# A change to a kernel

A Trainium2 kernel in Tile for eight cores. Each change is traced through the code before it is run; then its result is given, and at the end why.

## The inputs

From the reference program:

~~~python
kernel_name = 'mk_conv_seq_d1_conv_nchw128_1b53e5'
~~~

The reference program's inputs, by name, type and shape, before any split over the cores:

~~~text
x: bfloat16 [16, 128, 64, 64]
L0_conv_fc1_w: bfloat16 [256, 128]
L0_conv_fc1_b: bfloat16 [256]
L0_conv_dw_w: bfloat16 [256, 1, 3, 3]
L0_conv_dw_b: bfloat16 [256]
L0_conv_in_proj_w: bfloat16 [512, 256]
L0_conv_in_proj_b: bfloat16 [512]
L0_conv_x_proj_w: bfloat16 [2, 48, 256]
L0_conv_dt_proj_w: bfloat16 [2, 256, 16]
L0_conv_dt_proj_b: bfloat16 [2, 256]
L0_conv_A_log: bfloat16 [2, 256, 16]
L0_conv_Ds: bfloat16 [2, 256]
L0_conv_out_norm_w: bfloat16 [256]
L0_conv_out_norm_b: bfloat16 [256]
L0_conv_out_proj_w: bfloat16 [256, 256]
L0_conv_out_proj_b: bfloat16 [256]
L0_conv_norm_w: bfloat16 [256]
L0_conv_norm_b: bfloat16 [256]
L0_conv_fc2_w: bfloat16 [128, 256]
L0_conv_fc2_b: bfloat16 [128]
~~~

## The kernel

This version passes the check below.

~~~python
from contextlib import ExitStack
import concourse.bass as bass
import concourse.tile as tile
from concourse import mybir
from concourse.masks import make_identity
F32 = mybir.dt.float32
BF = mybir.dt.bfloat16
A = mybir.AluOpType
ACT = mybir.ActivationFunctionType
AX = mybir.AxisListType
TC = 128
NT = 32
NU = 16
CH = 512
GC = 16
NG = 128 // GC
def input_shard_spec():
    return {"x": (("core_a", "core_b", "hbm"), None, None, None)}
def kernel(tc, ins, outs):
    nc = tc.nc
    P = 128
    w = {k[len("L0_conv_"):]: v for k, v in ins.items() if k.startswith("L0_conv_")}
    x = ins["x"]
    out_v = outs[0].rearrange("(r b) c h w -> b c r (h w)", b=2)
    with ExitStack() as es:
        es.enter_context(nc.allow_non_contiguous_dma(reason="small parameter loads"))
        es.enter_context(nc.allow_low_precision(reason="bf16 activations"))
        pool = lambda name, bufs, space=None: es.enter_context(
            tc.tile_pool(name=name, bufs=bufs, **({"space": space} if space else {})))
        cst = pool("cst", 1)
        wk = pool("wk", 2)
        mn = pool("mn", 2)
        dr = pool("dr", 1, bass.MemoryType.DRAM)
        psA = pool("psA", 2, bass.MemoryType.PSUM)
        psY = pool("psY", 1, bass.MemoryType.PSUM)
        psF = pool("psF", 3, bass.MemoryType.PSUM)
        def ps():
            return psF.tile([P, CH], F32, name="psf")
        def big(name, shape=(P, 2, CH)):
            return wk.tile(list(shape), BF, name=name, tag="big", bufs=8)
        def small(name, shape=(P, CH)):
            return wk.tile(list(shape), BF, name=name, tag="small", bufs=4)
        uD = [dr.tile([8, P, TC], BF, name=f"uD{t}") for t in range(NT)]
        dtD = [dr.tile([8, P, TC], BF, name=f"dtD{t}") for t in range(NT)]
        bcD = [dr.tile([4, 2, 16, TC], BF, name=f"bcD{t}") for t in range(NT)]
        yD = [dr.tile([P, 8, TC], BF, name=f"yD{t}") for t in range(NU)]
        xiD = [dr.tile([P, 2, CH], BF, name=f"xiD{f}") for f in range(NU)]
        zD = [dr.tile([P, 2, CH], BF, name=f"zD{f}") for f in range(NU)]
        live = {}
        def a_load(f):
            xt = big("xt", (P, 2, 2, 256))
            rows = []
            for sl, lb in ((0, f), (1, NT - 1 - f)):
                r0, r1 = max(0, 2 * lb - 1), min(64, 2 * lb + 3)
                rows.append((r0 - (2 * lb - 1), r1 - r0))
                nc.sync.dma_start(out=xt[:, sl, :, 0:(r1 - r0) * 64],
                                  in_=x[:, :, r0:r1, :].rearrange("b c h w -> c b (h w)"))
            live["xt", f] = (xt, rows)
        s1 = small("s1", (P, 2, P))
        nc.scalar.dma_start(out=s1[:], in_=w["fc1_w"][:, :].rearrange("(h p) c -> p h c", p=P))
        a_load(0)
        ident = cst.tile([P, P], BF, name="ident")
        make_identity(nc, ident[:])
        vecs = [("dw_w", 18), ("fc1_b", 2), ("dw_b", 2), ("in_proj_b", 4), ("dt_proj_b", 4), ("out_norm_w", 2),
                ("out_norm_b", 2), ("out_proj_b", 2), ("norm_w", 2), ("norm_b", 2), ("fc2_b", 1), ("Ds", 4)]
        nv = sum(n for _, n in vecs)
        n1 = sum(n for _, n in vecs[:5])
        vb = cst.tile([P, nv], BF, name="vb")
        vf = cst.tile([P, nv], F32, name="vf")
        col = {}
        o = 0
        for name, n in vecs:
            col[name] = o
            o += n
        def load_vecs(part):
            for i, (name, n) in enumerate(part):
                o = col[name]
                if name == "dw_w":
                    nc.sync.dma_start(out=vb[:, o:o + n].rearrange("p (h t) -> p h t", h=2),
                                      in_=w["dw_w"][:, :, :, :].rearrange("(h p) o y x -> p h (o y x)", p=P))
                    continue
                src = w[name][:].rearrange("(h p) -> p h", p=P) if len(w[name].shape) == 1 else \
                    w[name][:, :].rearrange("k (h p) -> p (k h)", p=P)
                nc.sync.dma_start(out=vb[:, o:o + n], in_=src)
        load_vecs(vecs[:5])
        nc.vector.tensor_copy(vf[:, 0:n1], vb[:, 0:n1])
        def vec(name, i=0):
            return vf[:, col[name] + i:col[name] + i + 1]
        def transposed(dst, src_ap, rows, copy=nc.scalar.copy):
            p0 = ps()
            nc.tensor.matmul(p0[:, 0:rows], src_ap, ident[0:rows, 0:rows], start=True, stop=True)
            copy(dst, p0[:, 0:rows])
        stg = big("stg", (P, 4, 256))
        nc.sync.dma_start(out=stg[:], in_=w["in_proj_w"][:, :].rearrange("(h p) c -> p h c", p=P))
        s2 = small("s2", (48, 2, 256))
        nc.sync.dma_start(out=s2[:], in_=w["x_proj_w"][:, :, :].rearrange("k d c -> d k c"))
        s3 = small("s3", (P, 2, 2, 16))
        nc.sync.dma_start(out=s3[:], in_=w["dt_proj_w"][:, :, :].rearrange("k (h p) r -> p k h r", p=P))
        al = small("al", (P, P))
        for s in range(8):
            k, h = s // 4, s % 2
            nc.sync.dma_start(out=al[s * 16:(s + 1) * 16, :],
                              in_=w["A_log"][k, h * P:(h + 1) * P, :].rearrange("(c g) n -> c (g n)", g=8))
        pads = [cst.tile([P, 2, 2, 2, 4, 66], BF, name=f"pad{i}") for i in range(1)]
        for t in pads:
            nc.vector.memset(t[:], 0.0)
        fc1T = cst.tile([P, 256], BF, name="fc1T")
        for h in range(2):
            transposed(fc1T[:, h * P:(h + 1) * P], s1[:, h, :], P, nc.vector.tensor_copy)
        diag = cst.tile([P, 2, 9, P], BF, name="diag")
        for h in range(2):
            for t in range(9):
                i = col["dw_w"] + h * 9 + t
                nc.vector.tensor_scalar(diag[:, h, t, :], ident[:], vf[:, i:i + 1], None, A.mult)
        inT = cst.tile([P, 2, 512], BF, name="inT")
        for o in range(4):
            for ci in range(2):
                transposed(inT[:, ci, o * P:(o + 1) * P], stg[:, o, ci * P:(ci + 1) * P], P,
                           nc.scalar.copy if ci else nc.vector.tensor_copy)
        xpT = cst.tile([P, 2, 2, P], BF, name="xpT")
        nc.gpsimd.memset(xpT[:], 0.0)
        for k in range(2):
            for ci in range(2):
                transposed(xpT[:, k, ci, 0:48], s2[:, k, ci * P:(ci + 1) * P], 48, nc.vector.tensor_copy)
        dtT = cst.tile([P, 2, 2, P], BF, name="dtT")
        nc.gpsimd.memset(dtT[:], 0.0)
        for k in range(2):
            for h in range(2):
                p0 = ps()
                nc.tensor.matmul(p0[0:16, 0:P], s3[:, k, h, :], ident[:], start=True, stop=True)
                nc.vector.tensor_copy(dtT[0:16, k, h, :], p0[0:16, 0:P])
        def a_fc1(f, sl):
            pad = pads[0]
            xt, rows = live["xt", f]
            d0, nr = rows[sl]
            for h in range(2):
                p0 = ps()
                pv = p0[:, 0:2 * nr * 64]
                nc.tensor.matmul(pv, fc1T[:, h * P:(h + 1) * P], xt[:, sl, :, 0:nr * 64], start=True, stop=True)
                if d0 > 0:
                    nc.vector.memset(pad[:, h, sl, :, 0:d0, :], 0.0)
                if d0 + nr < 4:
                    nc.vector.memset(pad[:, h, sl, :, d0 + nr:4, :], 0.0)
                if nr == 4:
                    nc.scalar.activation(pad[:, h, sl, :, :, 1:65].rearrange("p b r c -> p (b r) c"),
                                         pv.rearrange("p (r c) -> p r c", c=64), ACT.Identity, bias=vec("fc1_b", h))
                else:
                    for b in range(2):
                        nc.scalar.activation(pad[:, h, sl, b, d0:d0 + nr, 1:65],
                                             pv.rearrange("p (b r c) -> p b r c", b=2, c=64)[:, b],
                                             ACT.Identity, bias=vec("fc1_b", h))
        def a_conv(f):
            pad = pads[0]
            banks = live["conv", f] = []
            for h in range(2):
                p0 = ps()
                for t in range(9):
                    dy, dx = t // 3, t % 3
                    nc.tensor.matmul(p0[:], diag[:, h, t, :],
                                     pad[:, h, :, :, dy:dy + 2, dx:dx + 64].rearrange("p s b r c -> p (s b) r c"),
                                     start=t == 0, stop=t == 8)
                banks.append(p0)
        def a_silu(f):
            h2 = live["h2", f] = big("h2")
            for h, p0 in enumerate(live.pop(("conv", f))):
                nc.scalar.activation(h2[:, h, :], p0[:], ACT.Silu, bias=vec("dw_b", h))
        def b_in(f):
            h2 = live["h2", f]
            xi = live["xi", f] = big("xi")
            zz = big("zz")
            for o in range(4):
                p0 = ps()
                for ci in range(2):
                    nc.tensor.matmul(p0[:], inT[:, ci, o * P:(o + 1) * P], h2[:, ci, :], start=ci == 0, stop=ci == 1)
                nc.scalar.activation((xi if o < 2 else zz)[:, o % 2, :], p0[:], ACT.Silu, bias=vec("in_proj_b", o))
            nc.sync.dma_start(out=xiD[f][:], in_=xi[:])
            nc.sync.dma_start(out=zD[f][:], in_=zz[:])
        def rev(k, ap):
            return ap if k == 0 else ap[:, ::-1]
        def b_xp(f, k):
            xi = live["xi", f]
            p0 = ps()
            for ci in range(2):
                nc.tensor.matmul(p0[:], xpT[:, k, ci, :], rev(k, xi[:, ci, :]), start=ci == 0, stop=ci == 1)
            dbl = live["dbl", f, k] = small("dbl")
            nc.scalar.copy(dbl[:], p0[:])
            for sl, t in ((0, f), (1, NT - 1 - f)):
                nc.sync.dma_start(out=bcD[t][k * 2:k * 2 + 2].rearrange("b a n t -> (a n) b t"),
                                  in_=dbl[16:48, sl * 2 * TC:(sl + 1) * 2 * TC].rearrange("p (b t) -> p b t", b=2))
        def c_dt(f):
            xi = live["xi", f]
            du = wk.tile([P, 2, 2, 8, TC], BF, name="du", tag="huge", bufs=1)
            dt, ut = du[:, 0], du[:, 1]
            for k in range(2):
                dbl = live["dbl", f, k]
                for h in range(2):
                    p1 = ps()
                    nc.tensor.matmul(p1[:], dtT[:, k, h, :], dbl[:], start=True, stop=True)
                    sv = lambda t: t[:, :, k * 4:k * 4 + 4, :].rearrange("p s (b h) t -> p s b h t", h=2)[:, :, :, h, :]
                    nc.scalar.activation(sv(dt), p1[:].rearrange("p (s b t) -> p s b t", s=2, b=2), ACT.Softplus,
                                         bias=vec("dt_proj_b", k * 2 + h))
                    nc.vector.tensor_tensor(sv(ut), sv(dt), rev(k, xi[:, h, :]).rearrange("p (s b t) -> p s b t", s=2, b=2), A.mult)
            for sl, t in ((0, f), (1, NT - 1 - f)):
                nc.sync.dma_start(out=dtD[t][:, :, :].rearrange("s c t -> c s t"), in_=dt[:, sl, :, :])
            live["ut", f] = ut
        def c_store(f):
            ut = live.pop(("ut", f))
            for sl, t in ((0, f), (1, NT - 1 - f)):
                nc.sync.dma_start(out=uD[t][:, :, :].rearrange("s c t -> c s t"), in_=ut[:, sl, :, :])
        def stage_b(f):
            b_in(f)
            b_xp(f, 0)
            b_xp(f, 1)
        a_fc1(0, 0)
        a_fc1(0, 1)
        a_conv(0)
        a_silu(0)
        stage_b(0)
        c_dt(0)
        c_store(0)
        an = wk.tile([P, 8, 16], BF, name="an", bufs=1)
        nc.scalar.activation(an[:].rearrange("p g n -> p (g n)"), al[:], ACT.Exp)
        wa = cst.tile([P, 8, 16, 8, 16], BF, name="wa")
        mask = mn.tile([P, 16, 8, 16], BF, name="mask", tag="ub", bufs=4)
        nc.vector.tensor_scalar(mask[:], ident[:].rearrange("p (s c) -> p c s", c=16).unsqueeze(3).broadcast_to([P, 16, 8, 16]),
                                -1.0, None, A.mult)
        for g in range(8):
            nc.vector.tensor_tensor(wa[:, g, :, :, :], mask[:],
                                    an[:, g, :].unsqueeze(1).unsqueeze(1).broadcast_to([P, 16, 8, 16]), A.mult)
        aT = [cst.tile([P, GC, TC + 1], F32, name=f"aT{i}") for i in range(3)]
        for t in aT:
            nc.gpsimd.memset(t[:, :, 0:1], 0.0)
        cX = [cst.tile([P, 8, TC], BF, name=f"cX{i}") for i in range(2)]
        for t in cX:
            nc.gpsimd.memset(t[:], 0.0)
        HB = [cst.tile([P, P * (TC + 1 + i)], BF, name=f"H{i}") for i in range(2)]
        H = [h[:, 0:P * (TC + 1)].rearrange("p (c t) -> p c t", c=P) for h in HB]
        HL = [HB[1][:, i * P * 65:(i + 1) * P * 65].rearrange("p (c t) -> p c t", c=P) for i in range(2)]
        chunk = {}
        def load_chunk(t):
            dtm = mn.tile([P, 8, TC], BF, name="dtm")
            nc.sync.dma_start(out=dtm[:], in_=dtD[t][:, :, :].rearrange("s (c g) t -> (s c) g t", g=8))
            bp = mn.tile([P, TC], BF, name="bp")
            for s in range(4):
                nc.sync.dma_start(out=bp[s * 32:s * 32 + 32, :],
                                  in_=bcD[t][s, 0, :, :].rearrange("n t -> (n t)").unsqueeze(0).broadcast_to([2, 16 * TC]))
            chunk[t] = (dtm, bp)
        def load_cx(t):
            for s in range(8):
                nc.sync.dma_start(out=cX[t % 2][s * 16:(s + 1) * 16, s, :], in_=bcD[t][s // 2, 1, :, :])
        ubs = {}
        def load_ub(i):
            t, g = divmod(i, NG)
            if t > NT:
                return
            t = min(t, NT - 1)
            ub = ubs[i] = mn.tile([P, GC, TC], BF, name="ub", bufs=4)
            nc.sync.dma_start(
                out=ub[:].rearrange("p c t -> p (c t)"),
                in_=uD[t][:, g * GC:(g + 1) * GC, :].rearrange("s c t -> s (c t)").unsqueeze(1).broadcast_to([8, 16, GC * TC]))
        def group(t, g):
            hc, hp = H[t % 2], H[(t + 1) % 2]
            dtm, bp = chunk[t]
            i = t * NG + g
            ub, at = ubs.pop(i), aT[i % 3]
            for hf in range(2):
                pa = psA.tile([P, 8, TC], F32, name="pa")
                for cg in range(8):
                    nc.tensor.matmul(pa[:, cg, :], wa[:, cg, 2 * g + hf, :, :].rearrange("p s n -> p (s n)"),
                                     dtm[:, cg, :], start=True, stop=True)
                nc.scalar.activation(at[:, hf * 8:hf * 8 + 8, 1:TC + 1], pa[:], ACT.Exp)
            bt = mn.tile([P, GC, TC + 1], BF, name="bt", bufs=3)
            if t == 0:
                nc.gpsimd.memset(bt[:, :, 0:1], 0.0)
            else:
                nc.scalar.copy(bt[:, :, 0:1], hp[:, g * GC:(g + 1) * GC, TC:TC + 1])
            nc.gpsimd.tensor_tensor(bt[:, :, 1:TC + 1], ub[:], bp[:].unsqueeze(1).broadcast_to([P, GC, TC]), A.mult)
            nc.vector.tensor_tensor_scan(hc[:, g * GC:(g + 1) * GC, :].rearrange("p c t -> p (c t)"),
                                         at[:].rearrange("p c t -> p (c t)"), bt[:].rearrange("p c t -> p (c t)"),
                                         0.0, A.mult, A.add)
            load_ub(i + 3)
        def group_half(g, hf):
            t = NT - 1
            dtm, bp = chunk[t]
            i = (t + hf) * NG + g
            ub = ubs.pop(i)
            at = aT[i % 3][:].rearrange("p c t -> p (c t)")[:, 0:GC * 65]
            atv = at.rearrange("p (c t) -> p c t", c=GC)
            nc.gpsimd.memset(atv[:, :, 0:1], 0.0)
            pa = psA.tile([P, GC, 64], F32, name="pa")
            for c in range(GC):
                nc.tensor.matmul(pa[:, c, :], wa[:, c % 8, 2 * g + c // 8, :, :].rearrange("p s n -> p (s n)"),
                                 dtm[:, c % 8, hf * 64:hf * 64 + 64], start=True, stop=True)
            nc.scalar.activation(atv[:, :, 1:65], pa[:], ACT.Exp)
            bt = mn.tile([P, GC, TC + 1], BF, name="bt", bufs=3)
            bt = bt[:].rearrange("p c t -> p (c t)")[:, 0:GC * 65]
            btv = bt.rearrange("p (c t) -> p c t", c=GC)
            nc.scalar.copy(btv[:, :, 0:1], H[0][:, g * GC:(g + 1) * GC, TC:TC + 1] if hf == 0 else
                           HL[0][:, g * GC:(g + 1) * GC, 64:65])
            nc.gpsimd.tensor_tensor(btv[:, :, 1:65], ub[:, :, hf * 64:hf * 64 + 64],
                                    bp[:, hf * 64:hf * 64 + 64].unsqueeze(1).broadcast_to([P, GC, 64]), A.mult)
            nc.vector.tensor_tensor_scan(HL[hf][:, g * GC:(g + 1) * GC, :].rearrange("p c t -> p (c t)"), at, bt, 0.0, A.mult, A.add)
            load_ub(i + 3)
        yts = {}
        def contract(t, hf, i0, i1):
            if i0 == 0:
                yts["p"] = psY.tile([P, 64, 8], F32, name="yp")
            yp, cx = yts["p"], cX[t % 2]
            hc, o = (HL[hf], 1) if t == NT - 1 else (H[t % 2], 1 + hf * 64)
            for i in range(i0, i1):
                n = min(8, 64 - i)
                nc.tensor.matmul(yp[:, i:i + n, :], hc[:, :, o + i],
                                 cx[:, :, hf * 64 + i:hf * 64 + i + n].rearrange("p s t -> p t s"), start=True, stop=True)
        def evac(t, hf):
            if hf == 0:
                yts[t] = mn.tile([P, 8, TC], BF, name="yt", bufs=2)
            yt, yp = yts[t], yts["p"]
            nc.scalar.copy(yt[:, 0:4, hf * 64:hf * 64 + 64], yp[:, :, 0:4].rearrange("p t s -> p s t"))
            o = 64 - hf * 64
            nc.scalar.copy(yt[:, 4:8, o:o + 64][:, :, ::-1], yp[:, :, 4:8].rearrange("p t s -> p s t"))
            if hf == 1 and t < NU:
                nc.sync.dma_start(out=yD[t][:], in_=yt[:])
        ones = cst.tile([P, P], BF, name="ones")
        opT = cst.tile([P, 2, 256], BF, name="opT")
        opbc = cst.tile([P, 2], F32, name="opbc")
        f2W = cst.tile([P, 2, P], BF, name="f2W")
        bfin = cst.tile([P, 1], F32, name="bfin")
        eps = cst.tile([P, 1], F32, name="eps")
        cd = cst.tile([P, P], BF, name="cd")
        co = cst.tile([P, P], BF, name="co")
        ld = cst.tile([P, 2, 2, P], BF, name="ld")
        def back_constants_0():
            load_vecs(vecs[5:])
        def back_constants_1():
            nc.vector.tensor_copy(vf[:, n1:], vb[:, n1:])
            nc.vector.memset(ones[:], 1.0 / 256)
            nc.vector.memset(co[:], -1.0 / 256)
            nc.vector.memset(eps[:], 1e-6)
            nc.vector.tensor_tensor(cd[:], ident[:], ones[:], A.subtract)
            dsum = wk.tile([P, 2], F32, name="dsum")
            ds = col["Ds"]
            nc.vector.tensor_tensor(dsum[:], vf[:, ds:ds + 2], vf[:, ds + 2:ds + 4], A.add)
            for ci in range(2):
                for o in range(2):
                    nc.vector.tensor_scalar(ld[:, ci, o, :], (cd if ci == o else co)[:], dsum[:, ci:ci + 1], None, A.mult)
        def back_constants_2():
            s4 = big("s4", (P, 2, 256))
            nc.sync.dma_start(out=s4[:], in_=w["out_proj_w"][:, :].rearrange("(h p) c -> p h c", p=P))
            for ci in range(2):
                p0 = ps()
                for o in range(2):
                    nc.tensor.matmul(p0[:, o * P:(o + 1) * P], s4[:, o, ci * P:(ci + 1) * P], ident[:], start=True, stop=True)
                mu = wk.tile([P, 1], F32, name="mu")
                nc.vector.tensor_reduce(mu[:], p0[:, 0:256], AX.X, A.add)
                nc.vector.tensor_scalar(mu[:], mu[:], 1.0 / 256, None, A.mult)
                nc.vector.tensor_scalar(opT[:, ci, :], p0[:, 0:256], mu[:], None, A.subtract)
            p0 = ps()
            ob = col["out_proj_b"]
            for h in range(2):
                nc.tensor.matmul(p0[:, 0:1], ones[:], vb[:, ob + h:ob + h + 1], start=h == 0, stop=h == 1)
            mu = wk.tile([P, 1], F32, name="mu")
            nc.vector.tensor_copy(mu[:], p0[:, 0:1])
            nc.vector.tensor_scalar(opbc[:], vf[:, ob:ob + 2], mu[:], None, A.subtract)
            s5 = small("s5", (P, 256))
            nc.sync.dma_start(out=s5[:], in_=w["fc2_w"][:, :])
            f2T = live["f2T"] = small("f2T", (P, 2, P))
            for ci in range(2):
                p0 = ps()
                nc.tensor.matmul(p0[:, 0:P], s5[:, ci * P:(ci + 1) * P], ident[:], start=True, stop=True)
                nc.vector.tensor_copy(f2T[:, ci, :], p0[:, 0:P])
                nc.vector.tensor_scalar(f2W[:, ci, :], p0[:, 0:P], vec("norm_w", ci), None, A.mult)
        def back_constants_3():
            f2T = live["f2T"]
            p0 = ps()
            nb = col["norm_b"]
            for ci in range(2):
                nc.tensor.matmul(p0[:, 0:1], f2T[:, ci, :], vb[:, nb + ci:nb + ci + 1], start=ci == 0, stop=ci == 1)
            nc.vector.tensor_tensor(bfin[:], vec("fc2_b"), p0[:, 0:1], A.add)
        bk = {}
        def rstds(sqs):
            banks, rs = [], []
            for sq in sqs:
                p0 = ps()
                for h in range(2):
                    nc.tensor.matmul(p0[:], ones[:], sq[:, h, :], start=h == 0, stop=h == 1)
                banks.append(p0)
            for p0 in banks:
                nc.scalar.activation(p0[:], p0[:], ACT.Ln, bias=eps[:])
            for p0 in banks:
                r = small("rs")
                nc.scalar.activation(r[:], p0[:], ACT.Exp, scale=-0.5)
                rs.append(r[:].unsqueeze(1).broadcast_to([P, 2, CH]))
            return rs
        def back_load(t):
            f = NT - 1 - t
            yo, xi, zz = big("yo", (P, 8, TC)), big("xi2"), big("zz2")
            nc.sync.dma_start(out=yo[:], in_=yD[f][:])
            nc.sync.dma_start(out=xi[:], in_=xiD[f][:])
            nc.sync.dma_start(out=zz[:], in_=zD[f][:])
            xr = small("xr")
            for sl, lb in ((0, f), (1, t)):
                nc.sync.dma_start(out=xr[:].rearrange("p (s b t) -> p s b t", s=2, b=2)[:, sl],
                                  in_=x[:, :, 2 * lb:2 * lb + 2, :].rearrange("b c h w -> c b (h w)"))
            bk[t] = dict(yo=yo, xi=xi, zz=zz, xr=xr)
        def back_centre(t):
            d = bk[t]
            yt, yo, xi = yts.pop(t), d["yo"], d["xi"]
            sq = d["sq"] = big("sq")
            yc = d["yc"] = big("yc")
            for o in range(2):
                p0 = ps()
                for sl in range(2):
                    n = 0
                    pv = p0[:, sl * 256:sl * 256 + 256]
                    y0, y1 = (yo, yt) if sl == 0 else (yt, yo)
                    for ci in range(2):
                        cw = (cd if ci == o else co)[:]
                        k0 = y0[:, 0:4, :].rearrange("p (b h) t -> p b h t", h=2)[:, :, ci, :]
                        k1 = y1[:, 4:8, :].rearrange("p (b h) t -> p b h t", h=2)[:, ::-1, ci, :]
                        for wt, src in ((cw, k0), (cw, k1), (ld[:, ci, o, :], xi[:, ci, sl * 256:sl * 256 + 256])):
                            nc.tensor.matmul(pv, wt, src, start=n == 0, stop=n == 5)
                            n += 1
                nc.scalar.activation(sq[:, o, :], p0[:], ACT.Square)
                nc.scalar.copy(yc[:, o, :], p0[:])
        def back_norms(t, u):
            d, e = bk.get(t), bk.get(u)
            rs = rstds(([d["sq"]] if d else []) + ([e["sq2"]] if e else []))
            if e:
                nc.vector.tensor_tensor(e["vv"][:], e["vv"][:], rs[-1], A.mult)
            if d:
                yc, zz = d["yc"], d["zz"]
                nc.vector.tensor_tensor(yc[:], yc[:], rs[0], A.mult)
                for h in range(2):
                    nc.vector.tensor_scalar(yc[:, h, :], yc[:, h, :], vec("out_norm_w", h), vec("out_norm_b", h), A.mult, A.add)
                nc.vector.tensor_tensor(zz[:], yc[:], zz[:], A.mult)
        def back_out(t):
            d = bk[t]
            zz = d["zz"]
            vv = d["vv"] = big("vv")
            sq2 = d["sq2"] = big("sq2")
            for o in range(2):
                p0 = ps()
                for ci in range(2):
                    nc.tensor.matmul(p0[:], opT[:, ci, o * P:(o + 1) * P], zz[:, ci, :], start=ci == 0, stop=ci == 1)
                nc.scalar.activation(sq2[:, o, :], p0[:], ACT.Square, bias=opbc[:, o:o + 1])
                nc.scalar.activation(vv[:, o, :], p0[:], ACT.Identity, bias=opbc[:, o:o + 1])
        def back_fin(t):
            d = bk.pop(t)
            f = NT - 1 - t
            p0 = ps()
            nc.tensor.matmul(p0[:], ident[:], d["xr"][:], start=True, stop=False)
            for ci in range(2):
                nc.tensor.matmul(p0[:], f2W[:, ci, :], d["vv"][:, ci, :], start=False, stop=ci == 1)
            mine = small("mine")
            nc.scalar.activation(mine[:], p0[:], ACT.Identity, bias=bfin[:])
            every = wk.tile([P, 8, CH], BF, name="every", tag="huge", bufs=1)
            with tc.collective(replica_groups=[list(range(8))], shared_outs=[every[:]], sems=1) as cc:
                (recv,) = cc.sems
                cc.remote_dma_broadcast_einops(every[:], mine[:], remote_sem=recv, repeat="R p f -> S p R f")
                cc.wait_inc(recv, 16, acquire=[every[:]])
            for sl, lb in ((0, f), (1, t)):
                for b in range(2):
                    o = (sl * 2 + b) * TC
                    nc.sync.dma_start(out=out_v[b, :, :, lb * TC:(lb + 1) * TC], in_=every[:, :, o:o + TC])
        plan = {}
        def at(t, g, fn, *args):
            plan.setdefault((t, g), []).append((fn, args))
        for t, g, fn, *args in (
                (0, 0, a_silu, 1), (0, 0, b_in, 1), (0, 0, a_load, 3), (0, 1, b_xp, 1, 0), (0, 2, b_xp, 1, 1),
                (0, 2, a_fc1, 2, 0), (0, 3, a_fc1, 2, 1), (0, 4, a_conv, 2), (0, 3, c_dt, 1), (0, 3, load_chunk, 1), (0, 4, c_store, 1), (0, 5, a_silu, 2),
                (0, 5, a_fc1, 3, 0), (0, 6, a_fc1, 3, 1), (0, 7, a_conv, 3)):
            at(t, g, fn, *args)
        for t in range(1, NU):
            if t + 2 < NU:
                at(t, 0, a_silu, t + 2)
            if t + 1 < NU:
                at(t, 0, b_in, t + 1)
                at(t, 1, b_xp, t + 1, 0)
                at(t, 2, b_xp, t + 1, 1)
                at(t, 3, c_dt, t + 1)
                at(t, 3, load_chunk, t + 1)
                at(t, 4, c_store, t + 1)
            if t + 3 < NU:
                at(t, 1, a_load, t + 3)
                at(t, 4, a_fc1, t + 3, 0)
                at(t, 5, a_fc1, t + 3, 1)
                at(t, 7, a_conv, t + 3)
        for t in range(NT):
            if NU <= t + 1 < NT:
                at(t, 5, load_chunk, t + 1)
            at(t, 4, load_cx, t)
            if t < NT - 2:
                for g in range(8):
                    hf, j = divmod(g, 4)
                    if j < 3:
                        at(t + 1, g, contract, t, hf, (0, 22, 43)[j], (22, 43, 64)[j])
                    else:
                        at(t + 1, g, evac, t, hf)
            if NU <= t < NT - 2:
                at(t + 1, 6, back_load, t)
                at(t + 2, 0, back_centre, t)
                at(t + 2, 1, back_norms, t, t - 1)
                at(t + 2, 6 - (t == NT - 3), back_out, t)
                at(t + 3, 6, back_fin, t) if t < NT - 3 else None
        T1, T2, T3 = NT - 1, NT - 2, NT - 3
        for t, g, fn, *args in (
                (T1, 0, contract, T2, 0, 0, 32), (T1, 1, contract, T2, 0, 32, 64), (T1, 2, evac, T2, 0),
                (T1, 2, contract, T2, 1, 0, 32), (T1, 2, back_load, T2), (T1, 3, contract, T2, 1, 32, 64), (T1, 4, evac, T2, 1),
                (T1, 5, back_centre, T2), (T1, 6, back_norms, T2, T3), (T1, 7, contract, T1, 0, 0, 64), (T1, 7, back_load, T1),
                (NT, 0, evac, T1, 0), (NT, 0, contract, T1, 1, 0, 64), (NT, 0, back_fin, T3), (NT, 0, evac, T1, 1),
                (NT, 0, back_out, T2), (NT, 1, back_centre, T1), (NT, 1, back_norms, T1, T2),
                (NT, 1, back_fin, T2), (NT, 1, back_out, T1), (NT, 2, back_norms, NT, T1), (NT, 2, back_fin, T1)):
            at(t, g, fn, *args)
        at(11, 3, back_constants_0)
        at(12, 3, back_constants_1)
        at(13, 3, back_constants_2)
        at(14, 3, back_constants_3)
        a_load(1)
        a_fc1(1, 0)
        a_fc1(1, 1)
        a_load(2)
        a_conv(1)
        load_chunk(0)
        load_ub(0)
        load_ub(1)
        load_ub(2)
        E = mybir.EngineType
        with tc.manual_schedule(engines={E.PE, E.Activation, E.DVE, E.Pool}):
            for t in range(NT + 1):
                for g in range(NG):
                    if t < NT - 1:
                        group(t, g)
                    elif t == NT - 1:
                        for k in (2 * g, 2 * g + 1):
                            group_half(k % 8, k // 8)
                    for fn, args in plan.get((t, g), ()):
                        fn(*args)
~~~

## The check

Each version is built for the chip and then run in the instruction-level simulator with its race detector on. The run must end, and the outputs must be finite and agree with the reference within bounds. A version can fail by a data race, a semaphore race, a deadlock, NaN or inf, wrong values, a read of memory that it has not written, or a refusal by the build. The simulator fills memory that was never written with NaN and refuses most reads of bytes that still belong to an earlier tile. Tile gives a tile its slot at its first write; tiles of one tag take their slots in the order in which the code first writes them, while other ready work may be reordered; a deadlock over slots is found when the kernel is built. The race detector takes semaphore waits and drains, with what follows from them, as order. Queue order serves between TensorE's matmuls and transposes, except in the row-tile case below; on another engine it does not order a compute instruction's write after an earlier compute instruction's read, whatever the distance. It also counts as data races, when nothing orders them, two engines on one PSUM bank and 32-partition quadrant, reads included; two matmuls from different row tiles of one tiling mode into one bank and quadrant; and two Pool instructions in which different Q7 cores both read or both write the same 16 partitions, the cores being counted from each operand's start partition. A wait on an engine's compute instruction covers its earlier compute instructions. Most reads of SBUF or PSUM bytes last written under another tensor's name are refused, padding included.

## Change 1, to the kernel above

~~~diff
--- before.py
+++ after.py
@@ -112,23 +112,6 @@
             for t in range(9):
                 i = col["dw_w"] + h * 9 + t
                 nc.vector.tensor_scalar(diag[:, h, t, :], ident[:], vf[:, i:i + 1], None, A.mult)
-        inT = cst.tile([P, 2, 512], BF, name="inT")
-        for o in range(4):
-            for ci in range(2):
-                transposed(inT[:, ci, o * P:(o + 1) * P], stg[:, o, ci * P:(ci + 1) * P], P,
-                           nc.scalar.copy if ci else nc.vector.tensor_copy)
-        xpT = cst.tile([P, 2, 2, P], BF, name="xpT")
-        nc.gpsimd.memset(xpT[:], 0.0)
-        for k in range(2):
-            for ci in range(2):
-                transposed(xpT[:, k, ci, 0:48], s2[:, k, ci * P:(ci + 1) * P], 48, nc.vector.tensor_copy)
-        dtT = cst.tile([P, 2, 2, P], BF, name="dtT")
-        nc.gpsimd.memset(dtT[:], 0.0)
-        for k in range(2):
-            for h in range(2):
-                p0 = ps()
-                nc.tensor.matmul(p0[0:16, 0:P], s3[:, k, h, :], ident[:], start=True, stop=True)
-                nc.vector.tensor_copy(dtT[0:16, k, h, :], p0[0:16, 0:P])
         def a_fc1(f, sl):
             pad = pads[0]
             xt, rows = live["xt", f]
@@ -200,22 +183,37 @@
                     nc.scalar.activation(sv(dt), p1[:].rearrange("p (s b t) -> p s b t", s=2, b=2), ACT.Softplus,
                                          bias=vec("dt_proj_b", k * 2 + h))
                     nc.vector.tensor_tensor(sv(ut), sv(dt), rev(k, xi[:, h, :]).rearrange("p (s b t) -> p s b t", s=2, b=2), A.mult)
-            for sl, t in ((0, f), (1, NT - 1 - f)):
-                nc.sync.dma_start(out=dtD[t][:, :, :].rearrange("s c t -> c s t"), in_=dt[:, sl, :, :])
-            live["ut", f] = ut
+            nc.sync.dma_start(out=dtD[f][:, :, :].rearrange("s c t -> c s t"), in_=dt[:, 0, :, :])
+            live["du", f] = (dt, ut)
         def c_store(f):
-            ut = live.pop(("ut", f))
-            for sl, t in ((0, f), (1, NT - 1 - f)):
-                nc.sync.dma_start(out=uD[t][:, :, :].rearrange("s c t -> c s t"), in_=ut[:, sl, :, :])
-        def stage_b(f):
-            b_in(f)
-            b_xp(f, 0)
-            b_xp(f, 1)
+            dt, ut = live.pop(("du", f))
+            g = NT - 1 - f
+            for dst, src in ((uD[f], ut[:, 0, :, :]), (dtD[g], dt[:, 1, :, :]), (uD[g], ut[:, 1, :, :])):
+                nc.sync.dma_start(out=dst[:, :, :].rearrange("s c t -> c s t"), in_=src)
         a_fc1(0, 0)
         a_fc1(0, 1)
         a_conv(0)
         a_silu(0)
-        stage_b(0)
+        inT = cst.tile([P, 2, 512], BF, name="inT")
+        for o in range(4):
+            for ci in range(2):
+                transposed(inT[:, ci, o * P:(o + 1) * P], stg[:, o, ci * P:(ci + 1) * P], P,
+                           nc.scalar.copy if ci else nc.vector.tensor_copy)
+        b_in(0)
+        xpT = cst.tile([P, 2, 2, P], BF, name="xpT")
+        nc.gpsimd.memset(xpT[:], 0.0)
+        for k in range(2):
+            for ci in range(2):
+                transposed(xpT[:, k, ci, 0:48], s2[:, k, ci * P:(ci + 1) * P], 48, nc.vector.tensor_copy)
+        dtT = cst.tile([P, 2, 2, P], BF, name="dtT")
+        nc.gpsimd.memset(dtT[:], 0.0)
+        for k in range(2):
+            for h in range(2):
+                p0 = ps()
+                nc.tensor.matmul(p0[0:16, 0:P], s3[:, k, h, :], ident[:], start=True, stop=True)
+                nc.vector.tensor_copy(dtT[0:16, k, h, :], p0[0:16, 0:P])
+        b_xp(0, 0)
+        b_xp(0, 1)
         c_dt(0)
         c_store(0)
         an = wk.tile([P, 8, 16], BF, name="an", bufs=1)
@@ -274,7 +272,7 @@
                 nc.gpsimd.memset(bt[:, :, 0:1], 0.0)
             else:
                 nc.scalar.copy(bt[:, :, 0:1], hp[:, g * GC:(g + 1) * GC, TC:TC + 1])
-            nc.gpsimd.tensor_tensor(bt[:, :, 1:TC + 1], ub[:], bp[:].unsqueeze(1).broadcast_to([P, GC, TC]), A.mult)
+            (nc.vector if t == 0 and g < 2 else nc.gpsimd).tensor_tensor(bt[:, :, 1:TC + 1], ub[:], bp[:].unsqueeze(1).broadcast_to([P, GC, TC]), A.mult)
             nc.vector.tensor_tensor_scan(hc[:, g * GC:(g + 1) * GC, :].rearrange("p c t -> p (c t)"),
                                          at[:].rearrange("p c t -> p (c t)"), bt[:].rearrange("p c t -> p (c t)"),
                                          0.0, A.mult, A.add)
@@ -321,7 +319,8 @@
             if hf == 1 and t < NU:
                 nc.sync.dma_start(out=yD[t][:], in_=yt[:])
         ones = cst.tile([P, P], BF, name="ones")
-        opT = cst.tile([P, 2, 256], BF, name="opT")
+        opW = cst.tile([P, 2, 256], BF, name="opW")
+        opB = cst.tile([P, 2, 256], BF, name="opB")
         opbc = cst.tile([P, 2], F32, name="opbc")
         f2W = cst.tile([P, 2, P], BF, name="f2W")
         bfin = cst.tile([P, 1], F32, name="bfin")
@@ -353,7 +352,8 @@
                 mu = wk.tile([P, 1], F32, name="mu")
                 nc.vector.tensor_reduce(mu[:], p0[:, 0:256], AX.X, A.add)
                 nc.vector.tensor_scalar(mu[:], mu[:], 1.0 / 256, None, A.mult)
-                nc.vector.tensor_scalar(opT[:, ci, :], p0[:, 0:256], mu[:], None, A.subtract)
+                nc.vector.tensor_scalar(opW[:, ci, :], p0[:, 0:256], mu[:], vec("out_norm_w", ci), A.subtract, A.mult)
+                nc.vector.tensor_scalar(opB[:, ci, :], p0[:, 0:256], mu[:], vec("out_norm_b", ci), A.subtract, A.mult)
             p0 = ps()
             ob = col["out_proj_b"]
             for h in range(2):
@@ -430,18 +430,17 @@
             if d:
                 yc, zz = d["yc"], d["zz"]
                 nc.vector.tensor_tensor(yc[:], yc[:], rs[0], A.mult)
-                for h in range(2):
-                    nc.vector.tensor_scalar(yc[:, h, :], yc[:, h, :], vec("out_norm_w", h), vec("out_norm_b", h), A.mult, A.add)
-                nc.vector.tensor_tensor(zz[:], yc[:], zz[:], A.mult)
+                nc.vector.tensor_tensor(yc[:], yc[:], zz[:], A.mult)
         def back_out(t):
             d = bk[t]
-            zz = d["zz"]
+            yc, zz = d["yc"], d["zz"]
             vv = d["vv"] = big("vv")
             sq2 = d["sq2"] = big("sq2")
             for o in range(2):
                 p0 = ps()
-                for ci in range(2):
-                    nc.tensor.matmul(p0[:], opT[:, ci, o * P:(o + 1) * P], zz[:, ci, :], start=ci == 0, stop=ci == 1)
+                for i, (wt, src) in enumerate(((opB, zz), (opW, yc))):
+                    for ci in range(2):
+                        nc.tensor.matmul(p0[:], wt[:, ci, o * P:(o + 1) * P], src[:, ci, :], start=i + ci == 0, stop=i + ci == 2)
                 nc.scalar.activation(sq2[:, o, :], p0[:], ACT.Square, bias=opbc[:, o:o + 1])
                 nc.scalar.activation(vv[:, o, :], p0[:], ACT.Identity, bias=opbc[:, o:o + 1])
         def back_fin(t):
@@ -451,17 +450,26 @@
             nc.tensor.matmul(p0[:], ident[:], d["xr"][:], start=True, stop=False)
             for ci in range(2):
                 nc.tensor.matmul(p0[:], f2W[:, ci, :], d["vv"][:, ci, :], start=False, stop=ci == 1)
-            mine = small("mine")
-            nc.scalar.activation(mine[:], p0[:], ACT.Identity, bias=bfin[:])
-            every = wk.tile([P, 8, CH], BF, name="every", tag="huge", bufs=1)
-            with tc.collective(replica_groups=[list(range(8))], shared_outs=[every[:]], sems=1) as cc:
-                (recv,) = cc.sems
-                cc.remote_dma_broadcast_einops(every[:], mine[:], remote_sem=recv, repeat="R p f -> S p R f")
-                cc.wait_inc(recv, 16, acquire=[every[:]])
-            for sl, lb in ((0, f), (1, t)):
-                for b in range(2):
-                    o = (sl * 2 + b) * TC
-                    nc.sync.dma_start(out=out_v[b, :, :, lb * TC:(lb + 1) * TC], in_=every[:, :, o:o + TC])
+            last = t >= NT - 2
+            for hf in range(2 if last else 1):
+                n = 256 if last else CH
+                lo = hf * n
+                mine = small("mine", (P, n))
+                nc.scalar.activation(mine[:], p0[:, lo:lo + n], ACT.Identity, bias=bfin[:])
+                every = mn.tile([P, 8, n], BF, name="every", tag="ub", bufs=4) if last else \
+                    wk.tile([P, 8, n], BF, name="every", tag="huge", bufs=1)
+                with tc.collective(replica_groups=[list(range(8))], shared_outs=[every[:]], sems=1) as cc:
+                    (recv,) = cc.sems
+                    cc.remote_dma_broadcast_einops(every[:], mine[:], remote_sem=recv, repeat="R p f -> S p R f")
+                    cc.wait_inc(recv, 16, acquire=[every[:]])
+                for sl, lb in ((0, f), (1, t)):
+                    for b in range(2):
+                        o = (sl * 2 + b) * TC - lo
+                        if 0 <= o < n:
+                            nc.sync.dma_start(out=out_v[b, :, :, lb * TC:(lb + 1) * TC], in_=every[:, :, o:o + TC])
+        def ln_warm():
+            r = wk.tile([P, 1], F32, name="warm", bufs=1)
+            nc.scalar.activation(r[:], eps[:], ACT.Ln)
         plan = {}
         def at(t, g, fn, *args):
             plan.setdefault((t, g), []).append((fn, args))
@@ -507,8 +515,8 @@
                 (T1, 0, contract, T2, 0, 0, 32), (T1, 1, contract, T2, 0, 32, 64), (T1, 2, evac, T2, 0),
                 (T1, 2, contract, T2, 1, 0, 32), (T1, 2, back_load, T2), (T1, 3, contract, T2, 1, 32, 64), (T1, 4, evac, T2, 1),
                 (T1, 5, back_centre, T2), (T1, 6, back_norms, T2, T3), (T1, 7, contract, T1, 0, 0, 64), (T1, 7, back_load, T1),
-                (NT, 0, evac, T1, 0), (NT, 0, contract, T1, 1, 0, 64), (NT, 0, back_fin, T3), (NT, 0, evac, T1, 1),
-                (NT, 0, back_out, T2), (NT, 1, back_centre, T1), (NT, 1, back_norms, T1, T2),
+                (NT, 0, evac, T1, 0), (NT, 0, back_fin, T3), (NT, 0, ln_warm), (NT, 0, contract, T1, 1, 0, 64), (NT, 0, evac, T1, 1),
+                (NT, 0, back_out, T2), (NT, 1, back_centre, T1), (NT, 1, back_norms, T1, T2), (NT, 1, ln_warm),
                 (NT, 1, back_fin, T2), (NT, 1, back_out, T1), (NT, 2, back_norms, NT, T1), (NT, 2, back_fin, T1)):
             at(t, g, fn, *args)
         at(11, 3, back_constants_0)
~~~

### Trace

1. Hunks in order.
 - The `inT`, `xpT` and `dtT` builds move below `a_silu(0)`. They touch psF (3 banks), tag `small` (s2, s3) and `stg`.
 - `c_dt` stores only `dtD[f]`. `c_store` stores `uD[f]`, `dtD[g]`, `uD[g]`. The key becomes `live["du", f]`, and `stage_b` is removed.
 - `group`: for t=0, g<2 the `bt` product runs on DVE.
 - `opT` becomes `opW` and `opB`, each [128,2,256] bf16 in `cst`.
 - `back_norms` writes the product into `yc`, and `back_out` runs four matmuls per output half.
 - `back_fin`: for t>=30 two 256-column halves, `every` under tag `ub`, two collectives.
 - `ln_warm` adds a [128,1] F32 tile. The plan order at (NT,0) changes.

2. Moved constants. Does any reader precede its writer? `a_fc1(0,*)` reads fc1T and `a_conv(0)` reads diag, both built above. `b_in(0)` reads inT, built just before it. `b_xp(0,k)` reads xpT and `c_dt(0)` reads dtT, both built before them. The two memsets still precede the partial writes, so xpT rows and columns 48..127 are zero.

3. Slots at startup. Tag `small` (4): s1, s2, s3, al, then dbl(0,0), dbl(0,1). The first needs s1's slot, freed by the fc1T transposes. The second needs s2's, freed by the xpT transposes, now still ahead of `b_xp`. dbl(1,0) and dbl(1,1) come later, after s3 and al have been read. Tag `big` (8): xt0, stg, h2, xi, zz, xt1, xt2 is seven. psF: `a_conv(0)` holds two banks until `a_silu(0)`, and no third-and-fourth allocation stands between. No wait points forward.

4. Split stores. f=1: `c_dt` at (0,3) writes dtD[1], then `load_chunk(1)` at (0,3) reads it. uD[1] is stored at (0,4), and its first reader is `load_ub(8)`, called at the end of `group(0,5)`. For the upper half, f=15 stores dtD[16] at (14,4) and `load_chunk(16)` reads at (15,5). f=0 stores dtD[31] before the loop. Every DRAM read follows its write in the code under the same tile, and the `huge` slot is held until the `c_store` reads. This closes.

5. DVE product. `bt` column 0 is written by the Pool memset and columns 1..128 by DVE: disjoint bytes. The scan reads both, and Tile tracks both writers. ub and bp are SBUF tensors at partition 0, so the Trainium skill's rule on DVE inputs starting in different quadrants is not met. Legal.

6. Algebra of `opW`/`opB`. Old: opT·(z·(w·y+b)). New: `(opB, zz)` plus `(opW, yc)` with yc = y·z, opW = (W−mu)·w and opB = (W−mu)·b. The partition of p0 is input channel ci·128+p, and vec(name, ci) has the same index, so the scaling is along the contraction. The values agree up to bf16 rounding. Flags: (0,0) start; (0,1) and (1,0) neither; (1,1) gives i+ci=2, stop. (0,1) and (1,0) give 1, so no early stop. The `tensor_scalar` takes one PSUM tensor and two fp32 [P,1] scalars, mu and vf, of one dtype. vf's second part is written by `back_constants_1` at (12,3), before (13,3).

7. Does the longer life of `yc` exhaust `big` (8)? Steady, at (T,6) in order fin(T−3), out(T−2), load(T−1): vv, zz, yc, then vv and sq2, at most 5; after out, 2 remain, load makes 5, centre makes 7. The tight place is T=31. After norms(29,28): vv28, zz29, yc29. load30 at (31,2): 6. out29 at (31,5) adds vv29 and sq2_29: exactly 8. Its matmuls free zz29 and yc29 (6), then centre30 adds sq and yc: 8. Then yo30, xi30, vv28, sq30 and sq2_29 go: zz30, yc30, vv29 = 3. load31: 6. fin29: 5. out30: 7, then 5. centre31: 7. All frees precede the needing write, so 8 slots suffice.

8. xr29, xr30, rs, rs at (31,6) is 4, with mine28 already sent. xr31 takes a freed rs slot. fin29 reads xr29, which then goes, and uses mine29 after that. At (NT,1): rs, rs are released by the DVE products before fin30. fin30 then has xr31, mine30a, mine30b, with xr30 read by its first matmul. fin31 is alike. No cycle.

9. `every` under `ub`. Size 8·256·2 = 4096 bytes equals GC·TC·2 = 4096. Are ub tiles left unpopped? group_half uses i up to (31+1)·8+7 = 263, and `load_ub(264)` has t=33 > 32 and returns. All are popped and read by Pool at t=31, before fin30. Four `every` tiles fit four slots. A peer's remote write into a slot still read as ub is the cross-core question: `shared_outs=[every[:]]` declares the tile to the collective, as for the `huge` tile. The builder's handshake lines are not printed. Each collective has its own `cc.sems` and waits for 16, so two halves do not share a count by the code.

10. Half indices. hf=0: o = 0, 128 kept; 256, 384 fail `0 <= o < n`. hf=1, lo=256: −256, −128 dropped; 0, 128 kept. Sources are `p0[:, lo:lo+256]`, so each of the four blocks leaves once. p0 stays live until the second ACT read.

11. Plan order. evac(T1,0) still precedes contract(T1,1), so psY's one slot is freed first. fin29 uses psF only. `ln_warm` reads eps, set at (12,3). Ln(1e-6) is about −13.8, finite, and never read.

12. Space (bytes per partition, padded to 32).
 - cst: ident 256, vb 96, vf 192, pad 4224, fc1T 512, diag 4608, inT 2048, xpT 1024, dtT 1024, wa 32768, aT 24768, cX 4096, HB 66304, ones 256, opW+opB 2048, opbc/bfin/eps 96, f2W 512, cd+co 512, ld 1024 = 146368.
 - wk: big 16384, small 4096, huge 8192, an 256, dsum 64, mu 64, warm 32 = 29088.
 - mn: dtm 4096, bp 512, ub 16384, bt 12384, yt 4096 = 37472.
 - Total 212928. The Trainium skill's SBUF page gives about 208 KiB usable on trn2, 212992 bytes. 64 bytes remain; before the change, 1120. It fits by the printed tiles; any further reserve by the builder is not printed.

13. Weighing. Orders, slots, algebra and indices close. The riskiest new access is the remote write into a former ub slot, closed by `shared_outs=[every[:]]` with `acquire=[every[:]]`. The remaining doubt is the 64-byte margin, which would show as a refusal by the build. The forecast is a pass.

Verdict before the run: it passes the check (chance of passing: 76 in 100).

### Result

The version was refused by the build.

~~~text
ValueError: Not enough space for pool "mn" with 36.59375 kb per partition, max_allocated=0 in MemoryType.SB. There was 36.5 kb per partition left
Pool allocated at kernel.py:36
~~~

## Trying a fix

The message says that `mn` asks for 36.59375 kb, which is 37472 bytes, with 36.5 kb, or 37376, left: 96 bytes short. Step 12 counts the same 37472 for `mn`, but takes 208 KiB as the limit. The left figure, added to its 175456 for `cst` and `wk`, gives 212832, 160 less than that. The change added 1024 bytes (`opW` and `opB` for `opT`) and 32 (`warm`), where 960 were spare. A repair has to supply at least 96 bytes; dropping `warm` gives 32. The tile `an` holds 256 bytes of `wk` throughout, though only the `wa` products read it. It can use a `ub` slot, as `mask` does: `an`, `mask`, ub0 and ub1 fill four slots, and ub2 takes `an`'s after the last `wa` product.

~~~diff
--- before.py
+++ after.py
@@ -217,5 +217,5 @@
         c_dt(0)
         c_store(0)
-        an = wk.tile([P, 8, 16], BF, name="an", bufs=1)
+        an = mn.tile([P, 8, 16], BF, name="an", tag="ub", bufs=4)
         nc.scalar.activation(an[:].rearrange("p g n -> p (g n)"), al[:], ACT.Exp)
         wa = cst.tile([P, 8, 16, 8, 16], BF, name="wa")
~~~

`wk` shrinks by 256 bytes and `mn` keeps its size, since `ub` slots are already 4096 bytes: 37632 are left for 37472, a margin of 160. `load_ub(2)` now waits for the `wa` products, which depend on nothing later, and ub3 still takes the slot of `mask`. The remaining risk is a fault that the refusal hid, most likely in the halved collectives whose `every` tiles reuse `ub` slots, or in the full `big` tag. Chance of passing: 83 in 100.

The patched version passed the check.

The pass confirms that the pools fit and that no second fault of this kind of run stood behind the refusal; the patched version was not run on a chip. The patch cures the fault and keeps all of change 1. It gives up one overlap: the load of ub2, which had a free slot before, now waits for the `wa` products. The 160 bytes of margin follow from the sums and were not printed by a run.

## Why change 1 failed

The first half of the rule comes from the message: a pool must fit the space left by the open pools before it, each tag counting its slots at its largest tile for as long as the pool is open, here to the kernel's end. What protected these lines before was only the spare room, which was smaller than the growth. What takes the bytes missing below 208 KiB is not printed. A small tile can save its room by sharing a tag whose slots are already at least as large, where the next user of its slot can wait for its last reader.

On a chip. The build refuses this version, so no program exists and nothing reaches a chip.

The trace in hindsight. Step 12 went wrong. Its tile sums are right, and its total for "mn" is the message's figure exactly. It then said "64 bytes remain" and "It fits by the printed tiles", taking the page's "about 208 KiB usable" as exactly 212992 bytes. By the message's room, "before the change, 1120" was really 960. The approximate figure and a margin of 64 bytes, two padded tiles of 32, were grounds to leave the step open and rank a refusal first. The printed code shows the growth, 1024 bytes for the second matrix and 32 for `warm`, against a spare of about 1 KiB. The 160 bytes below 208 KiB stand on no printed line.

Step 13 did name the margin as the remaining doubt, but called the remote write into a former `ub` slot the riskiest access. The patched version keeps that write and passes.

Step 2 has a slip on which nothing rests: the copies fill all 128 rows of `xpT[:, k, ci, 0:48]`, so only columns 48..127 of `xpT` stay zero. The rows that stay zero, 16..127, are those of `dtT`.

To carry over. Where a change adds a tile under a tag of its own, or enlarges a tag's slots, in a nearly full SBUF, add the pools up in bytes and treat the roughly 208 KiB as an upper estimate. A remainder of tens of bytes is no evidence of fit, since here 160 bytes lay outside the printed tiles.
